# A change to a kernel

A Trainium2 kernel in raw Bass. Each change is traced through the code before it is run; then its result is given, and at the end why.

## The inputs

From the reference program:

~~~python
kernel_name = 'mk_gnn_ffn_d1_gnn_r8_481e9d'
~~~

The reference program's inputs, by name, type and shape:

~~~text
x: float32 [12500, 256]
src: int32 [200000]
dst: int32 [200000]
edge_weight: float32 [200000]
L0_gnn_W1: float32 [256, 256]
L0_gnn_b1: float32 [256]
L0_gnn_W2: float32 [256, 256]
L0_gnn_b2: float32 [256]
L0_ffn_W1: float32 [256, 1024]
L0_ffn_b1: float32 [1024]
L0_ffn_Wg: float32 [1024, 8]
L0_ffn_bg: float32 [8]
L0_ffn_Wd: float32 [8, 1024, 256]
L0_ffn_bd: float32 [8, 256]
~~~

## The kernel

This version passes the check below. Parts that the changes do not touch are left out, as marked.

~~~python
import concourse.bass as bass
from concourse import mybir
from contextlib import ExitStack
P = 128
def bass_gnn_then_routed_ffn(
    nc: bass.Bass,
    x: bass.AP,
    src: bass.AP,
    dst: bass.AP,
    edge_weight: bass.AP,
    gnn_W1: bass.AP,
    gnn_b1: bass.AP,
# ... lines 13 to 21 left out
):
    f32, i32, i16 = mybir.dt.float32, mybir.dt.int32, mybir.dt.int16
    ALU, ACT, AX = mybir.AluOpType, mybir.ActivationFunctionType, mybir.AxisListType
    N, C = x.shape
    E = dst.shape[0]
    HID = ffn_W1.shape[1]
    NX = ffn_Wg.shape[1]
    KC = C // P
    KH = HID // P
    T = 4
    GE = T * P
    W = 96
    SLOTS = 8
    HALF = SLOTS // 2
    ITERS = -(-E // (GE * SLOTS))
    NG = ITERS * SLOTS
    NH = NG // HALF
    NB = -(-N // P)
    LAST = N - (NB - 1) * P
    NPAD = NB * P
    LEAD = 3
    DEPTH = 5
    AGG = NPAD + W
    GCH = -(-NG // P)
    AHEAD = 4
    TBL = NG + AHEAD * HALF
    FULL_ROWS = E // GE
    LAST_EDGES = E - FULL_ROWS * GE
    BODY = (GCH - 1) * P
    TAILG = NG - BODY
    NT = NB + NX - 1
    QB = 4
    RING = 2 * QB
# ... lines 55 to 58 left out
    PG = P + NX
    PERB = 512 // PG
    FUSED = 2 * PERB
# ... lines 62 to 75 stand in the diff
    ctx = ExitStack()
    with ctx:
        def sb(name, shape, dt=f32):
            return ctx.enter_context(nc.sbuf_tensor(name, shape, dt))
        def ps(name, shape):
            return ctx.enter_context(nc.psum_tensor(name, shape, f32))
        def sem(name):
            return ctx.enter_context(nc.semaphore(name))
        aggT = sb("aggT", [P, KC, AGG])
        rows = sb("rows", [P, SLOTS, T, C])
        tdst = sb("tdst", [P, T, TBL])
        twgt = sb("twgt", [P, T, TBL])
        tsrc = sb("tsrc", [P, T, TBL], i16)
        idx = sb("idx", [P, AHEAD, HALF, T], i32)
        S = sb("S", [P, HALF, T, W])
        Sov = sb("Sov", [P, T, W])
# ... lines 92 to 98 left out
        identg = sb("identg", [P, KH, PG])
        b1col = sb("b1col", [P, KH])
        brow = sb("brow", [P, 2 * C + NX])
        zb = sb("zb", [P, C])
        ident = sb("ident", [P, P])
# ... lines 104 to 114 stand in the diff
        zexp = sb("zexp", [P, C])
        work = sb("work", [P, 16 * C])
        HT = work[:, 0:HID].rearrange("p (k n) -> p k n", k=KH)
        hid = work[:, HID:2 * HID].rearrange("p (k n) -> p k n", k=KH)
        payh = work[:, 2 * HID:3 * HID]
        w0 = 3 * HID
# ... lines 121 to 131 stand in the diff
        iota_w, tnum = iota_p[:, 0:W], iota_p[:, 0:NT]
        node = sb("node", [P, NB])
# ... lines 134 to 141 left out
        rdst_i, rsrc_i, rwgt, rdst, rsrc, rrel = table(0, i32), table(1, i32), table(2), table(3), table(4), table(5)
# ... lines 143 to 170 left out
        pB = ps("pB", [P, 1024])
        pC = ps("pC", [P, 1024])
        pOV = pZ[:, C:C + KC * W]
# ... lines 174 to 177 left out
        def group_sum(u):
            at = u % 2 * C
            return pA[:, u // 2, at:at + KC * W]
        block = ctx.enter_context(nc.Block())
        s_held = {e.engine: sem(f"held_{n}") for n, e in
                  (("sync", nc.sync), ("pool", nc.gpsimd), ("dve", nc.vector), ("act", nc.scalar))}
# ... lines 184 to 208 stand in the diff
        s_gath = [[sem(f"rows_gathered_{l}_{i}") for i in range(SLOTS)] for l in range(2)]
        s_S = [sem(f"S_ready_{l}") for l in range(2)]
        s_mm = [sem(f"group_multiplied_{l}") for l in range(2)]
        s_add = [sem(f"group_added_{l}") for l in range(2)]
        s_ovS = [sem(f"overflow_S_ready_{l}") for l in range(2)]
        s_ovmm = [sem(f"overflow_multiplied_{l}") for l in range(2)]
        s_ovadd = [sem(f"overflow_added_{l}") for l in range(2)]
# ... lines 216 to 224 left out
        s_h1st = sem("h1_stored")
# ... lines 226 to 264 left out
        def need(eng, semaphore, value):
            if isinstance(value, int) and value < 1:
                return
            eng.wait_ge(semaphore, value)
        def hold(eng, semaphore, value):
            if isinstance(value, int) and value < 1:
                return
            eng.wait_ge(semaphore, value)
            if not isinstance(value, int):
                eng.sem_inc(s_held[eng.engine], 1)
        class Steps:
            def __init__(self, eng, semaphore):
                self.eng, self.sem, self.base, self.n = eng, semaphore, 0, 0
            def then(self, ins, own=False):
                self.n += 1
                ins.then_inc(self.sem, 1)
                (hold if own else need)(self.eng, self.sem, self.base + self.n)
# ... lines 282 to 284 left out
        def runs(eng, count):
            yield 0
            with eng.Fori(1, count - 1) as i:
                yield i
            yield count - 1
# ... lines 290 to 293 left out
        def half_flags(eng, h):
            v = eng.value_load(regs[0:1, bass.ds(h, 1), 0], min_val=0, max_val=(1 << 17) - 1)
            return v >> 16, (v >> 8) & 255, v & 255
        def overflow_windows(eng, g):
            ws = eng.value_load(wins[0:1, bass.ds(g, 1), 0], min_val=0, max_val=NG * P)
            we = eng.value_load(wins[0:1, bass.ds(g, 1), 1], min_val=0, max_val=NG * P)
            return ws, we
        def ticks(eng, start, end, tick):
            with eng.If(start < end):
                with eng.Fori(start, end) as j:
                    tick(nc.s_assert_within(j, 0, NB - 1, skip_runtime_bounds_check_because=
# ... lines 305 to 346 stand in the diff
            for at, frm in ((0, gnn_b1), (C, gnn_b2), (2 * C, ffn_bg)):
                n = frm.shape[0]
# ... lines 349 to 352 left out
            sp.sem_inc(s_free[0], 1)
# ... lines 354 to 398 left out
        def _(pool):
# ... lines 400 to 407 left out
            pool.affine_select(out=flip[:, :], in_=ones[:, :], compare_op=ALU.is_equal, fill=0.0, base=-(P - 1),
                               pattern=[[1, P]], channel_multiplier=1).then_inc(s_const, 1)
            pool.affine_select(out=upto[:, :], in_=zeros[:, 0, :], compare_op=ALU.is_gt, fill=-1.0, base=0,
                               pattern=[[1, P]], channel_multiplier=-1).then_inc(s_const, 1)
            for t in (tdst, twgt, tsrc):
                pool.memset(t[:, :, NG:TBL], 0.0).then_inc(s_tbl_clear, 1)
            for to, pattern, base, per_lane in ((woff, [[W, KWIN + 1]], 0, 0),
                                                (prefer, [[-1, NX]], NX, 0), (iota_p, [[1, P]], 0, 0),
# ... lines 416 to 449 stand in the diff
                hold(pool, s_ids, t + 1)
                pool.indirect_dma_start(payx[:, q, :], None, pay_d,
                                        bass.IndirectOffsetOnAxis(ids[:, r:r + 1], 0)).then_inc(s_pg[q], 16)
            def scatter(t, q, r):
                hold(pool, s_o, t + 3)
                pool.indirect_dma_start(out, bass.IndirectOffsetOnAxis(ids[:, r:r + 1], 0), obuf[:, q, :],
                                        None, bounds_check=N - 1, oob_is_err=False).then_inc(s_out[q], 16)
# ... lines 457 to 466 left out
        def _(act):
            def copy_table(n):
                c = n % GCH
# ... lines 470 to 502 stand in the diff
                hold(act, s_z[layer], j + 1)
                act.activation(stage[:, :, :], aggT[:, :, block_of(j)],
                               ACT.Copy).then_inc(s_stage[layer], 1)
            def exponent(layer, j):
                act.wait_ge(s_zb[layer], j + 2)
                act.wait_ge(s_elu[layer], j + 1)
                act.activation(zneg[:, :], zb[:, :], ACT.Relu, scale=-1.0).then_inc(s_zneg[layer], 1)
                act.wait_ge(s_zneg[layer], j + 1)
                act.activation(zexp[:, :], zneg[:, :], ACT.Exp, scale=-1.0).then_inc(s_zexp[layer], 1)
            def tick1(j, h):
                if flows(0, j):
                    stage_block(0, j, h)
                exponent(0, j)
                if flows(0, j):
                    hold(act, s_stage[0], j + 2)
                    act.activation(aggT[:, :, block_of(j)], zeros[:, :, :], ACT.Copy).then_inc(s_blkclear, 1)
            def tick2(j, h):
# ... lines 520 to 531 left out
                act.activation(payh[:, FUSED * P:], pT[:, C:C + (KH - FUSED) * P], ACT.Copy).then_inc(s_payc, 1)
                if flows(4, j):
                    act.wait_ge(s_hb, j + 2)
                    act.wait_ge(s_log, j + 2)
# ... lines 536 to 544 stand in the diff
                        ticks(act, start, end, lambda j: (tick1, tick2)[layer](j, h))
                _, start, end = half_flags(act, NH)
# ... lines 547 to 553 left out
            GATE, NUM = per_node(4), per_node(12)
# ... lines 555 to 564 left out
            def copy_half(t, b2):
                act.wait_ge(s_eT, t + 1)
                act.wait_ge(s_y, t + 1)
                act.activation(HTx[:, b2, 0:KH // 2, :],
                               (pB, pC)[b2][:, 0:512].rearrange("p (k n) -> p k n", k=KH // 2),
                               ACT.Copy).then_inc(s_eTa, 1)
# ... lines 571 to 574 left out
        @block.vector
        def _(dve):
# ... lines 577 to 600 stand in the diff
                tc.then(v.tensor_scalar(Qi, Di, 5, None, ALU.arith_shift_right))
                tc.then(v.tensor_copy(Q, Qi))
                tc.then(v.tensor_scalar(D, Q, 21846.0, None, ALU.mult))
# ... lines 604 to 653 stand in the diff
            tc.then(v.tensor_copy(NVf[:, 0:NG], pROW[1]))
            tc.then(v.tensor_scalar(HIr[:, 0:NG], NVf[:, 0:NG], float(W), float(W - 1), ALU.mult, ALU.add))
# ... lines 656 to 669 left out
            tc.then(v.tensor_reduce(A[:, 0:NH], HIr[:, 0:NG].rearrange("o (h g) -> o h g", g=HALF),
                                    axis=AX.X, op=ALU.max))
# ... lines 672 to 674 left out
                A, B, d = B, A, 2 * d
            tc.then(v.tensor_copy(R[:, 0:NH], A[:, 1:NH + 1]))
            tc.then(v.tensor_scalar(R[:, 0:NH], R[:, 0:NH], 7, None, ALU.arith_shift_right))
            tc.then(v.tensor_copy(A[:, 0:NH], R[:, 0:NH]))
            tc.then(v.tensor_scalar(A[:, 0:NH], A[:, 0:NH], -1.0, float(NB - 1), ALU.mult, ALU.add))
            tc.then(v.tensor_scalar(B[:, 0:NH], tnum[0:1, 0:NH], float(LEAD), None, ALU.add))
            tc.then(v.tensor_tensor(A[:, 0:NH], A[:, 0:NH], B[:, 0:NH], ALU.min))
            INC4, STA4 = (a[:, 0:NG].rearrange("o (h g) -> o h g", g=HALF) for a in (INC, STA))
            tc.then(v.tensor_tensor(FL, INC4[:, :, HALF - 1], STA4[:, :, 0], ALU.subtract))
            tc.then(v.tensor_scalar(FL, FL, 1.0, 65536.0, ALU.min, ALU.mult))
            tc.then(v.memset(FLX[:, NH:NH + 1], 0.0))
            tc.then(v.tensor_tensor(FLX[:, 1:NH + 1], FLX[:, 1:NH + 1], A[:, 0:NH], ALU.add))
# ... lines 687 to 693 stand in the diff
            for sm in (s_zb[0], s_zb[1], s_xn2, s_hb, s_elu[0], s_elu[1], s_var2, s_xTc, s_lg):
                dve.sem_inc(sm, 1)
            dve.sem_inc(s_o, 2)
            dve.wait_ge(s_const, NCONST)
            dve.wait_ge(s_tcopied, 3 * GCH)
            dve.wait_ge(s_tbl_clear, 3)
            dve.wait_ge(s_regs, 1)
            dve.wait_ge(s_aggclear, 2)
            def build_S(layer, g, half):
                dve.wait_ge(s_mm[layer], g + (SLOTS - HALF + 1))
                for t in range(T):
                    last = v.tensor_scalar(S[:, half, t, :], iota_w[:, :], tdst[:, t, bass.ds(g, 1)],
                                           twgt[:, t, bass.ds(g, 1)], ALU.is_equal, ALU.mult)
                last.then_inc(s_S[layer], 1)
# ... lines 708 to 725 left out
            def bases_of(h, u):
                pair = dve.value_load(regs[0:1, bass.ds(h, 1), 1 + u // 2], min_val=0,
                                      max_val=(1 << 2 * PACK) - 1)
                return [nc.s_assert_within(one, 0, N - 1, skip_runtime_bounds_check_because=
                                           "a dst is below the number of nodes")
                        for one in (pair & ((1 << PACK) - 1), pair >> PACK)]
            def wide_groups(layer, h):
                hold(dve, s_add[layer], HALF * h + HALF)
                for u in range(0, HALF, 2):
# ... lines 735 to 751 stand in the diff
                dve.wait_ge(s_elu[layer], j + 1)
                v.tensor_tensor(zb[:, :], pZ[:, 0:C], brow[:, layer * C:(layer + 1) * C], ALU.add)\
                 .then_inc(s_zb[layer], 1)
            def elu(layer, j, to):
                dve.wait_ge(s_zexp[layer], j + 2)
                v.tensor_scalar(zexp[:, :], zexp[:, :], -1.0, None, ALU.add).then_inc(s_eln[layer], 1)
# ... lines 758 to 762 left out
            def tick1(j):
                z_biased(0, j)
                elu(0, j, hout).then_inc(s_elu[0], 1)
# ... lines 766 to 775 left out
            def tick2(j):
# ... lines 777 to 796 left out
                if flows(1, j):
# ... lines 798 to 800 left out
                    v.tensor_tensor(x1, zb[:, :], xb, ALU.add).then_inc(s_elu[1], 1)
                    dve.wait_ge(s_elu[1], j + 2)
                    bc.then(v.bn_stats(bstat[:, :], x1), own=True)
                    v.bn_aggr(bmv[:, :], bstat[:, :]).then_inc(s_var2, 1)
            for layer in range(2):
                if layer:
                    dve.wait_ge(s_blkclear, NB)
                    dve.wait_ge(s_w, 8 * 16)
                    for s in range(SLOTS):
                        dve.wait_ge(s_gath[0][s], 16 * T * ITERS)
                    for at in range(AHEAD):
                        stage_idx(layer, at, at)
                    tc.then(v.memset(pC[:, :], 0.0))
# ... lines 814 to 827 stand in the diff
                if layer == 0:
                    tick1(NB)
# ... lines 830 to 836 left out
            DL, EX, SC, OH, CNT, INC, PL = (gate(n) for n in range(7))
            MX, EM, SM, RS, GATE, SMX, VAL, AT, FARV, PLACE, TIL, LAN, NUM = (per_node(n) for n in range(13))
# ... lines 839 to 858 left out
            HB = NB // 2
# ... lines 860 to 939 left out
            dve.wait_ge(s_out[0], 16 * (NT // QB))
            output(NT - 1, 0)
        @block.tensor
        def _(pe):
            mm = nc.tensor.matmul
# ... lines 945 to 950 stand in the diff
                at = NG - c * P - cnt
                for to, vector in zip(pROW, (gvec(0), gvec(3))):
# ... lines 953 to 971 stand in the diff
            for sm in (s_xT, s_hT, s_z[0], s_z[1], s_log, s_hback):
                pe.sem_inc(sm, 1)
            pe.sem_inc(s_y, 2)
            def products(slot, Sx, to, semaphore):
                for k in range(KC):
                    for t in range(T):
                        last = mm(to[:, k * W:(k + 1) * W], rows[:, slot, t, k * P:(k + 1) * P], Sx[:, t, :],
                                  start=(t == 0), stop=(t == T - 1))
                last.then_inc(semaphore, 1)
# ... lines 981 to 987 left out
            def tick1(j):
                z_part(0, j)
            def tick2(j):
# ... lines 991 to 1007 left out
                if flows(3, j):
                    pe.wait_ge(s_hb, j + 2)
                    for m in range(KH):
                        for k in range(KC):
                            last = mm(pB[:, m * P:(m + 1) * P], w1[:, k, m * P:(m + 1) * P], xnT[:, k, :],
                                      start=(k == 0), stop=(k == KC - 1))
                    last.then_inc(s_hT, 1)
                if flows(0, j):
                    z_part(1, j)
                if flows(2, j):
                    pe.wait_ge(s_xn2, j + 2)
                    pe.wait_ge(s_payc, j + 2)
# ... lines 1020 to 1055 stand in the diff
            pe.wait_ge(s_payc, NB + DEPTH + 1)
            pe.wait_ge(s_hb, NB + 5)
            HB = NB // 2
            for to, what in ((pB, upto), (pC, ones)):
                for n in range(2):
                    last = mm(to[:, n * 512:n * 512 + HB * NX], what[:, :],
# ... lines 1062 to 1115 left out
~~~

## The check

Each version is built for the chip and then run in the instruction-level simulator with its race detector on. The run must end, and the outputs must be finite and agree with the reference within bounds. A version can fail by a data race, a semaphore race, a deadlock, NaN or inf, wrong values, a read of memory that it has not written, or a refusal by the build. The simulator fills memory that was never written with NaN and refuses most reads of bytes that still belong to an earlier tile.

## Change 1, to the kernel above

~~~diff
--- before.py
+++ after.py
@@ -62,14 +62,16 @@
     EPS = 1e-5
     PACK = 14
     KWIN = (N - 1) // W
-    LNC = NB // T
-    LNI = LNC // SLOTS
-    LNB = 4
-    LTAIL = NB - LNC * T
+    LNT = 7
+    LNR = LNT * P
+    LNC = NB // LNT
+    RAWI = LNC // 2
+    LNSHORT = LNC * LNR - N
     assert NH - 1 + LEAD >= NB
     assert SLOTS == 2 * HALF and HALF == 4 and NB < 256 and NPAD < (1 << PACK)
     assert NB % (2 * LB) == 0 and C + (KH - FUSED) * P <= 512 and 0 < TAILG <= 32 and FULL_ROWS > BODY
-    assert LNC == LNI * SLOTS and SLOTS % LNB == 0 and 3 * GCH <= LNC and LTAIL == 2 and NT % RING == 1 and NH < P
+    assert NB == LNC * LNT and LNC == 2 * RAWI and RAWI % 2 == 1 and LNC == 14 and NT % RING == 1 and NH < P
+    assert ITERS % 2 == 1 and ITERS > RAWI + 2
     xn_d = nc.dram_tensor("xn_scratch", [N, C], f32, kind="Internal").ap()
     h1_d = nc.dram_tensor("h1_scratch", [NPAD, C], f32, kind="Internal").ap()
     pay_d = nc.dram_tensor("pay_scratch", [NPAD, PAY], f32, kind="Internal").ap()
@@ -104,11 +106,6 @@
         flip = sb("flip", [P, P])
         ones = sb("ones", [P, P])
         upto = sb("upto", [P, P])
-        stats = sb("stats", [P, LNB, T, 6])
-        mv = sb("mv", [P, LNB, T, 2])
-        std = sb("std", [P, LNB, T])
-        rstd = sb("rstd", [P, LNB, T])
-        nmr = sb("nmr", [P, LNB, T])
         zeros = sb("zeros", [P, KC, P])
         stage = sb("stage", [P, KC, P])
         zneg = sb("zneg", [P, C])
@@ -121,11 +118,29 @@
         xnT = work[:, w0:w0 + C].rearrange("p (k n) -> p k n", k=KC)
         xn2, x1, xb = (work[:, w0 + C * n:w0 + C * (n + 1)] for n in (1, 2, 3))
         hout = payh[:, 0:C]
+        xc = [work[:, at:at + LNT * C].rearrange("p (t c) -> p t c", t=LNT) for at in (0, 2 * HID + C)]
+        assert LNT * C <= 2 * HID and 2 * HID + C + LNT * C <= 16 * C
         bstat = sb("bstat", [P, 6])
         bmv = sb("bmv", [P, 2])
         bstd = sb("bstd", [P, 2])
         lgpart = sb("lgpart", [P, 2, NX])
         LG = sb("LG", [P, NB + DEPTH + 1, NX])
+        lgflat = LG[:, :, :].rearrange("p b e -> p (b e)")
+        lg0 = 0
+        def of_logits(*shape):
+            nonlocal lg0
+            n = 1
+            for d in shape:
+                n *= d
+            lg0 += n
+            assert lg0 <= (NB + DEPTH + 1) * NX
+            return lgflat[:, lg0 - n:lg0]
+        stats = of_logits(SLOTS, T, 6).rearrange("p (s t k) -> p s t k", s=SLOTS, t=T)
+        mv = of_logits(SLOTS, T, 2).rearrange("p (s t k) -> p s t k", s=SLOTS, t=T)
+        std, rstd, nmr = (of_logits(SLOTS, T).rearrange("p (s t) -> p s t", s=SLOTS) for _ in range(3))
+        xstats = of_logits(LNT, 6).rearrange("p (t k) -> p t k", t=LNT)
+        xmv = of_logits(LNT, 2).rearrange("p (t k) -> p t k", t=LNT)
+        xstd, xrstd, xnmr = (of_logits(LNT) for _ in range(3))
         epsc = sb("epsc", [P, 1])
         prefer = sb("prefer", [P, NX])
         iota_p = sb("iota_p", [P, P])
@@ -184,25 +199,31 @@
         s_const = sem("constants_ready")
         NCONST = 10
         s_rows_clear = sem("edge_rows_padded")
-        s_rows = sem("edge_rows_loaded")
+        s_rows = [sem(f"edge_rows_loaded_{n}") for n in ("src", "dst", "weight")]
         s_w = sem("weights_loaded")
         s_tchain = sem("dve_table_step")
         s_float = sem("edge_rows_float")
+        s_rel = sem("edge_rows_relative")
         s_tT = sem("table_transposed")
         s_tcopied = sem("table_copied")
         s_gvec = sem("group_vectors_ready")
         s_grow = sem("group_rows_ready")
         s_regs = sem("register_table_ready")
         s_tbl_clear = sem("tables_cleared")
-        s_xin = [sem(f"x_loaded_{i}") for i in range(SLOTS)]
-        s_xst = [sem(f"xn_stored_{i}") for i in range(SLOTS)]
-        s_ln = sem("dve_layernorm_step")
-        s_var = sem("variance_ready")
-        s_std = sem("std_ready")
-        s_nmr = sem("layernorm_scales_ready")
-        s_nd = sem("normalised_by_dve")
-        s_na = sem("normalised_by_act")
-        s_np = sem("normalised_by_pool")
+        s_st = sem("row_statistics_taken")
+        s_var = sem("row_variance_ready")
+        s_std = sem("row_std_ready")
+        s_rstd = sem("row_rstd_ready")
+        s_nmr = sem("row_scales_ready")
+        s_na = sem("rows_normalised")
+        s_xin = sem("x_chunk_loaded")
+        s_xs = sem("x_chunk_statistics_taken")
+        s_xvar = sem("x_chunk_variance_ready")
+        s_xstd = sem("x_chunk_std_ready")
+        s_xrstd = sem("x_chunk_rstd_ready")
+        s_xnmr = sem("x_chunk_scales_ready")
+        s_xna = sem("x_chunk_normalised")
+        s_xst = sem("x_chunk_stored")
         s_aggclear = sem("aggT_cleared")
         s_blkclear = sem("aggT_block_cleared")
         s_idx = [sem(f"indices_staged_{l}") for l in range(2)]
@@ -305,42 +326,22 @@
                                             "the table's last end is the number of blocks"))
         @block.sync
         def _(sp):
-            def x_chunk(c):
-                return x[bass.ds(c * (T * P), T * P), :].rearrange("(p t) f -> p t f", t=T)
-            def xn_chunk(c):
-                return xn_d[bass.ds(c * (T * P), T * P), :].rearrange("(p t) f -> p t f", t=T)
-            XAHEAD = SLOTS - 2
-            for c in range(4):
-                sp.dma_start(rows[:, c, :, :], x_chunk(c)).then_inc(s_xin[c], 16)
+            tables = ((rsrc_i, src, s_rows[0]), (rdst_i, dst, s_rows[1]), (rwgt, edge_weight, s_rows[2]))
+            def body(to, frm, done):
+                sp.dma_start(to[:, 0:GCH - 1, :],
+                             frm[0:BODY * GE].rearrange("(c p e) -> p c e", p=P, e=GE)).then_inc(done, 16)
+            def tail(to, frm, done):
+                sp.dma_start(to[0:FULL_ROWS - BODY, GCH - 1, :],
+                             frm[BODY * GE:FULL_ROWS * GE].rearrange("(p e) -> p e", e=GE)).then_inc(done, 16)
+                sp.dma_start(to[FULL_ROWS - BODY:FULL_ROWS - BODY + 1, GCH - 1, 0:LAST_EDGES],
+                             frm[FULL_ROWS * GE:E].rearrange("(a e) -> a e", a=1)).then_inc(done, 16)
+            body(*tables[0])
+            body(*tables[1])
             sp.wait_ge(s_rows_clear, 3)
-            for to, frm in ((rdst_i, dst), (rsrc_i, src), (rwgt, edge_weight)):
-                sp.dma_start(to[:, 0:GCH - 1, :],
-                             frm[0:BODY * GE].rearrange("(c p e) -> p c e", p=P, e=GE)).then_inc(s_rows, 16)
-                sp.dma_start(to[0:FULL_ROWS - BODY, GCH - 1, :],
-                             frm[BODY * GE:FULL_ROWS * GE].rearrange("(p e) -> p e", e=GE)).then_inc(s_rows, 16)
-                sp.dma_start(to[FULL_ROWS - BODY:FULL_ROWS - BODY + 1, GCH - 1, 0:LAST_EDGES],
-                             frm[FULL_ROWS * GE:E].rearrange("(a e) -> a e", a=1)).then_inc(s_rows, 16)
-            for c in range(4, XAHEAD):
-                sp.dma_start(rows[:, c, :, :], x_chunk(c)).then_inc(s_xin[c], 16)
-            for i in runs(sp, LNI):
-                for s in range(SLOTS):
-                    c = SLOTS * i + s
-                    to = (s + XAHEAD) % SLOTS
-                    if not isinstance(i, int) or c + XAHEAD <= LNC:
-                        need(sp, s_xst[to], 16 * (i + 1 if s >= 2 else i))
-                        if isinstance(i, int) and c + XAHEAD == LNC:
-                            sp.dma_start(rows[:, to, 0, :], x[LNC * T * P:(NB - 1) * P, :]).then_inc(s_xin[to], 16)
-                            sp.dma_start(rows[0:LAST, to, 1, :], x[(NB - 1) * P:N, :]).then_inc(s_xin[to], 16)
-                        else:
-                            sp.dma_start(rows[:, to, :, :], x_chunk(c + XAHEAD)).then_inc(s_xin[to], 16)
-                    sp.wait_ge(s_nd, c + 1)
-                    sp.wait_ge(s_na, c + 1)
-                    sp.wait_ge(s_np, c + 1)
-                    sp.dma_start(xn_chunk(c), rows[:, s, :, :]).then_inc(s_xst[s], 16)
-            sp.wait_ge(s_nd, LNC + 1)
-            sp.wait_ge(s_na, LNC + 1)
-            sp.dma_start(xn_d[LNC * T * P:(NB - 1) * P, :], rows[:, 0, 0, :]).then_inc(s_xst[0], 16)
-            sp.dma_start(xn_d[(NB - 1) * P:N, :], rows[0:LAST, 0, 1, :]).then_inc(s_xst[0], 16)
+            tail(*tables[0])
+            tail(*tables[1])
+            body(*tables[2])
+            tail(*tables[2])
             for to, frm in ((wg1, gnn_W1), (wg2, gnn_W2), (w1, ffn_W1),
                             (identg[:, :, P:PG], ffn_Wg)):
                 sp.dma_start(to[:, :, :], frm.rearrange("(k p) n -> p k n", p=P)).then_inc(s_w, 16)
@@ -416,34 +417,36 @@
                                                 (node, [[P, NB]], 0, 1)):
                 pool.iota(to[:, :], pattern, base=base, channel_multiplier=per_lane,
                           allow_small_or_imprecise_dtypes=True).then_inc(s_const, 1)
-            for i in runs(pool, LNI):
-                for s in range(SLOTS):
-                    c = SLOTS * i + s
-                    hold(pool, s_nmr, c + 1)
-                    pool.tensor_scalar(rows[:, s, T - 1, :], rows[:, s, T - 1, :], mv[:, s % LNB, T - 1, 0:1],
-                                       rstd[:, s % LNB, T - 1:T], ALU.subtract, ALU.mult).then_inc(s_np, 1)
-            for layer, source in ((0, xn_d), (1, h1_d)):
-                if layer == 0:
-                    pool.wait_ge(s_xst[0], 16 * (LNI + 2))
-                    for s in range(1, SLOTS):
-                        pool.wait_ge(s_xst[s], 16 * LNI)
-                else:
-                    pool.wait_ge(s_h1st, 16 * NB)
-                def iteration(i, par):
-                    for s in range(SLOTS):
-                        g = SLOTS * i + s
-                        if s % HALF == 0:
-                            hold(pool, s_idx[layer], 2 * i + s // HALF + 1)
-                        hold(pool, s_mm[layer], g + 1)
-                        for t in range(T):
-                            at = idx[:, 2 * par + s // HALF, s % HALF, t:t + 1]
-                            pool.indirect_dma_start(rows[:, s, t, :], None, source,
-                                                    bass.IndirectOffsetOnAxis(at, 0))\
-                                .then_inc(s_gath[layer][s], 16)
-                with pool.Fori(0, ITERS // 2) as q:
-                    for par in range(2):
-                        iteration(2 * q + par, par)
-                iteration(ITERS - 1, (ITERS - 1) % 2)
+            def gathers(layer, source, i, par, half):
+                for u in range(HALF):
+                    s = half * HALF + u
+                    if u == 0:
+                        hold(pool, s_idx[layer], 2 * i + half + 1)
+                    hold(pool, s_mm[layer], SLOTS * i + s + 1)
+                    for t in range(T):
+                        at = idx[:, 2 * par + half, u, t:t + 1]
+                        pool.indirect_dma_start(rows[:, s, t, :], None, source,
+                                                bass.IndirectOffsetOnAxis(at, 0))\
+                            .then_inc(s_gath[layer][s], 16)
+            def iteration(layer, source, i, par):
+                for half in range(2):
+                    gathers(layer, source, i, par, half)
+            with pool.Fori(0, RAWI // 2) as q:
+                for par in range(2):
+                    iteration(0, x, 2 * q + par, par)
+            iteration(0, x, RAWI - 1, (RAWI - 1) % 2)
+            gathers(0, x, RAWI, RAWI % 2, 0)
+            pool.wait_ge(s_xst, 16 * LNC + 1)
+            gathers(0, xn_d, RAWI, RAWI % 2, 1)
+            with pool.Fori((RAWI + 1) // 2, ITERS // 2) as q:
+                for par in range(2):
+                    iteration(0, xn_d, 2 * q + par, par)
+            iteration(0, xn_d, ITERS - 1, (ITERS - 1) % 2)
+            pool.wait_ge(s_h1st, 16 * NB)
+            with pool.Fori(0, ITERS // 2) as q:
+                for par in range(2):
+                    iteration(1, h1_d, 2 * q + par, par)
+            iteration(1, h1_d, ITERS - 1, (ITERS - 1) % 2)
             pool.wait_ge(s_payst, 16 * NB)
             pool.wait_ge(s_x1st, 16 * NB)
             def gather(t, q, r):
@@ -470,33 +473,15 @@
                 cnt = P if c < GCH - 1 else TAILG
                 act.wait_ge(s_tT, n + 1)
                 at = NG - c * P - cnt
-                act.activation((tdst, tsrc, twgt)[n // GCH][:, :, at:at + cnt],
+                act.activation((tsrc, tdst, twgt)[n // GCH][:, :, at:at + cnt],
                                pB[:, (n % 2) * 512:(n % 2 + 1) * 512].rearrange("p (t g) -> p t g", t=T)[:, :, 0:cnt],
                                ACT.Copy).then_inc(s_tcopied, 1)
-            def root(c, par, n):
-                act.wait_ge(s_var, c + 1)
-                act.activation(std[:, par, 0:n], mv[:, par, 0:n, 1], ACT.Sqrt, bias=epsc[:, :]).then_inc(s_std, 1)
-            def normalise(c, slot, par, n):
-                act.wait_ge(s_nmr, c + 1)
-                for t in range(1, max(n - 1, 2)):
-                    last = act.activation(rows[:, slot, t, :], rows[:, slot, t, :], ACT.Identity,
-                                          bias=nmr[:, par, t:t + 1], scale=rstd[:, par, t:t + 1])
-                last.then_inc(s_na, 1)
-            for i in runs(act, LNI):
-                for s in range(SLOTS):
-                    c = SLOTS * i + s
-                    root(c, s % LNB, T)
-                    if isinstance(c, int) and c >= LNC - 3 * GCH:
-                        copy_table(c - (LNC - 3 * GCH))
-                    if not (isinstance(c, int) and c == 0):
-                        normalise(c - 1, (s - 1) % SLOTS, (s - 1) % LNB, T)
-            root(LNC, 0, LTAIL)
-            normalise(LNC - 1, SLOTS - 1, LNB - 1, T)
-            normalise(LNC, 0, 0, LTAIL)
-            act.wait_ge(s_tcopied, 3 * GCH)
+            for n in range(3 * GCH):
+                copy_table(n)
             act.wait_ge(s_const, NCONST)
             act.wait_ge(s_grow, 1)
-            act.activation(aggT[:, 1, :], zeros[:, 0, 0:1].to_broadcast([P, AGG]), ACT.Copy).then_inc(s_aggclear, 1)
+            act.wait_ge(s_tcopied, 3 * GCH)
+            act.activation(aggT[:, 0, :], zeros[:, 0, 0:1].to_broadcast([P, AGG]), ACT.Copy).then_inc(s_aggclear, 1)
             act.wait_ge(s_regs, 1)
             def stage_block(layer, j, h):
                 act.wait_ge(s_add[layer], HALF * h + HALF)
@@ -536,9 +521,59 @@
                     act.activation(HT, hid, ACT.Gelu).then_inc(s_gelu, 1)
             for sm in (s_stage[0], s_zexp[0], s_stage[1], s_zexp[1], s_std2, s_gelu, s_payc):
                 act.sem_inc(sm, 1)
+            def chunk_rows(c):
+                at = c * LNR - ((c + 3) >> 4) * LNSHORT - ((c + 2) >> 4) * LNR
+                return bass.ds(at if isinstance(c, int) else nc.s_assert_within(
+                    at, 0, N - LNR, skip_runtime_bounds_check_because="the last chunk ends at the last row"), LNR)
+            def load_chunk(c, buf):
+                act.dma_start(xc[buf], x[chunk_rows(c), :].rearrange("(p t) f -> p t f", t=LNT)).then_inc(s_xin, 16)
+            def row_root(pair, s):
+                act.wait_ge(s_var, pair + 1)
+                act.activation(std[:, s:s + 2, :], mv[:, s:s + 2, :, 1], ACT.Sqrt, bias=epsc[:, :]).then_inc(s_std, 1)
+            def row_normalise(pair, s):
+                act.wait_ge(s_nmr, pair + 1)
+                for n in range(2):
+                    for t in range(T):
+                        last = act.activation(rows[:, s + n, t, :], rows[:, s + n, t, :], ACT.Identity,
+                                              bias=nmr[:, s + n, t:t + 1], scale=rstd[:, s + n, t:t + 1])
+                    last.then_inc(s_na, 1)
+            def chunk_root(c):
+                act.wait_ge(s_xvar, c + 1)
+                act.activation(xstd[:, :], xmv[:, :, 1], ACT.Sqrt, bias=epsc[:, :]).then_inc(s_xstd, 1)
+            def chunk_normalise(c, buf):
+                act.wait_ge(s_xnmr, c + 1)
+                for t in range(LNT):
+                    last = act.activation(xc[buf][:, t, :], xc[buf][:, t, :], ACT.Identity,
+                                          bias=xnmr[:, t:t + 1], scale=xrstd[:, t:t + 1])
+                last.then_inc(s_xna, 1)
+            def chunk_store(c, buf):
+                hold(act, s_xna, c + 1)
+                hold(act, s_xst, 16 * c + 1)
+                act.dma_start(xn_d[chunk_rows(c), :].rearrange("(p t) f -> p t f", t=LNT), xc[buf])\
+                   .then_inc(s_xst, 16)
+            load_chunk(0, 0)
+            act.sem_inc(s_xst, 1)
+            for pair in range(HALF // 2):
+                row_root(pair, 2 * pair)
+            for pair in range(HALF // 2):
+                row_normalise(pair, 2 * pair)
+            with act.Fori(0, RAWI) as i:
+                for half in range(2):
+                    h = 2 * i + half
+                    _, start, end = half_flags(act, h)
+                    ticks(act, start, end, lambda j: tick1(j, h))
+                    ahead = (1 - half) * HALF
+                    row_root(2 * h + 2, ahead)
+                    row_normalise(2 * h + 2, ahead)
+                    chunk_root(h)
+                    row_root(2 * h + 3, ahead + 2)
+                    row_normalise(2 * h + 3, ahead + 2)
+                    chunk_normalise(h, half)
+                    chunk_store(h, half)
+                    load_chunk(h + 1, 1 - half)
             act.preload_act_table(ACT.Exp)
             for layer in range(2):
-                with act.Fori(0, ITERS) as i:
+                with act.Fori(0 if layer else RAWI, ITERS) as i:
                     for half in range(2):
                         h = 2 * i + half
                         _, start, end = half_flags(act, h)
@@ -577,24 +612,34 @@
             v = nc.vector
             tc = Steps(dve, s_tchain)
             tc.then(v.memset(epsc[:, :], EPS))
-            dve.wait_ge(s_const, 4)
-            v.tensor_copy(identg[:, :, 0:P], ident[:, :].unsqueeze(1).to_broadcast([P, KH, P])).then_inc(s_const, 1)
+            v.memset(aggT[:, 1, :], 0.0).then_inc(s_aggclear, 1)
+            def stage_idx(layer, h, at):
+                to = idx[:, bass.ds(at, 1), :, :].rearrange("p a g t -> p (a g) t")
+                v.tensor_copy(to, tsrc[:, :, bass.ds(h * HALF, HALF)].rearrange("p t g -> p g t"))\
+                 .then_inc(s_idx[layer], 1)
             def tables():
-                dve.wait_ge(s_rows, 9 * 16)
                 parts = ((P, slice(0, GCH - 1)), (TAILG, slice(GCH - 1, GCH)))
+                dve.wait_ge(s_rows[0], 3 * 16)
                 for n, c in parts:
                     v.tensor_copy(rsrc[0:n, c, :], rsrc_i[0:n, c, :]).then_inc(s_float, 1)
+                dve.wait_ge(s_rows[1], 3 * 16)
+                for n, c in parts:
                     tc.then(v.tensor_copy(rdst[0:n, c, :], rdst_i[0:n, c, :]))
                 LO, HI, D, Q = gvec(0), gvec(1), gvec(2), gvec(3)
                 Di, Qi, NVi = gvec(5, i32), gvec(6, i32), gvec(7, i32)
                 tc.then(v.memset(flat[:, 6 * RW:6 * RW + 2 * GCH], 0.0))
                 for n, c in parts:
-                    v.tensor_reduce(LO[0:n, c], rdst[0:n, c, :], axis=AX.X, op=ALU.min)
-                    tc.then(v.tensor_reduce(HI[0:n, c], rdst[0:n, c, :], axis=AX.X, op=ALU.max))
+                    tc.then(v.tensor_reduce(LO[0:n, c], rdst[0:n, c, :], axis=AX.X, op=ALU.min))
+                dve.wait_ge(s_tcopied, GCH)
+                dve.wait_ge(s_tbl_clear, 3)
+                for at in range(AHEAD):
+                    stage_idx(0, at, at)
                 for c in range(GCH):
                     n = P if c < GCH - 1 else TAILG
                     v.tensor_scalar(rrel[0:n, c, :], rdst[0:n, c, :], LO[0:n, c:c + 1], None, ALU.subtract)\
-                     .then_inc(s_float, 1)
+                     .then_inc(s_rel, 1)
+                for n, c in parts:
+                    tc.then(v.tensor_reduce(HI[0:n, c], rdst[0:n, c, :], axis=AX.X, op=ALU.max))
                 assert W == 96
                 tc.then(v.tensor_tensor(D, HI, LO, ALU.subtract))
                 tc.then(v.tensor_copy(Di, D))
@@ -604,50 +649,9 @@
                 tc.then(v.tensor_copy(Di, D))
                 tc.then(v.tensor_scalar(NVi, Di, 16, None, ALU.arith_shift_right))
                 v.tensor_copy(Q, NVi).then_inc(s_gvec, 1)
-            lnc = Steps(dve, s_ln)
-            def statistics(c, slot, par, n):
-                for t in range(n):
-                    last = v.bn_stats(stats[:, par, t, :], rows[:, slot, t, :])
-                lnc.then(last, own=True)
-                for t in range(n):
-                    last = v.bn_aggr(mv[:, par, t, :], stats[:, par, t, :])
-                last.then_inc(s_var, 1)
-            def scales(c, slot, par, n):
-                dve.wait_ge(s_std, c + 1)
-                lnc.then(v.reciprocal(rstd[:, par, 0:n], std[:, par, 0:n]))
-                v.scalar_tensor_tensor(out=nmr[:, par, 0:n], in0=mv[:, par, 0:n, 0], scalar=-1.0,
-                                       in1=rstd[:, par, 0:n], op0=ALU.mult, op1=ALU.mult).then_inc(s_nmr, 1)
-                v.tensor_scalar(rows[:, slot, 0, :], rows[:, slot, 0, :], mv[:, par, 0, 0:1], rstd[:, par, 0:1],
-                                ALU.subtract, ALU.mult).then_inc(s_nd, 1)
-            for i in runs(dve, LNI):
-                if isinstance(i, int) and i == 1:
-                    tables()
-                first_chunk = isinstance(i, int) and i == 0
-                lnc.base, lnc.n = 0 if first_chunk else 2 * SLOTS * i - 1, 0
-                for s in range(SLOTS):
-                    c = SLOTS * i + s
-                    dve.wait_ge(s_xin[s], 16 * (i + 1))
-                    need(dve, s_na, c - (LNB - 1))
-                    need(dve, s_np, c - (LNB - 1))
-                    statistics(c, s, s % LNB, T)
-                    if s or not first_chunk:
-                        scales(c - 1, (s - 1) % SLOTS, (s - 1) % LNB, T)
-            lnc.base, lnc.n = 2 * LNC - 1, 0
-            dve.wait_ge(s_xin[0], 16 * (LNI + 2))
-            dve.wait_ge(s_na, LNC - (LNB - 1))
-            dve.wait_ge(s_np, LNC - (LNB - 1))
-            statistics(LNC, 0, 0, LTAIL)
-            scales(LNC - 1, SLOTS - 1, LNB - 1, T)
-            scales(LNC, 0, 0, LTAIL)
-            def stage_idx(layer, h, at):
-                to = idx[:, bass.ds(at, 1), :, :].rearrange("p a g t -> p (a g) t")
-                v.tensor_copy(to, tsrc[:, :, bass.ds(h * HALF, HALF)].rearrange("p t g -> p g t"))\
-                 .then_inc(s_idx[layer], 1)
-            dve.wait_ge(s_tcopied, 3 * GCH)
-            for at in range(AHEAD):
-                stage_idx(0, at, at)
-            dve.wait_ge(s_grow, 1)
-            v.memset(aggT[:, 0, :], 0.0).then_inc(s_aggclear, 1)
+            tables()
+            dve.wait_ge(s_const, 4)
+            v.tensor_copy(identg[:, :, 0:P], ident[:, :].unsqueeze(1).to_broadcast([P, KH, P])).then_inc(s_const, 1)
             dve.wait_ge(s_grow, 1)
             LOr, HIr, NVf, INC, STA = grow(1, i32), grow(0), grow(2), grow(3), grow(4)
             tc.then(v.tensor_copy(LOr[:, 0:NG], pROW[0]))
@@ -687,7 +691,7 @@
             tc.then(v.scalar_tensor_tensor(out=FLX[:, 2:NH + 1], in0=A[:, 0:NH - 1], scalar=256.0,
                                            in1=FLX[:, 2:NH + 1], op0=ALU.mult, op1=ALU.add))
             tc.then(v.tensor_copy(regs[0:1, :, 0], FLX))
-            tc.then(v.memset(work[:, :], 0.0))
+            tc.then(v.memset(work[:, LNT * C:2 * HID + C], 0.0))
             tc.then(v.memset(pZ[:, :], 0.0))
             tc.then(v.memset(pT[:, 0:C], 0.0))
             v.memset(bmv[:, :], 1.0).then_inc(s_regs, 1)
@@ -735,17 +739,48 @@
                     bases = bases_of(h, u)
                     for n in range(2):
                         overflow(layer, HALF * h + u + n, bases[n])
-            def edges_half(layer, h):
-                for u in range(0, HALF, 2):
-                    g = HALF * h + u
-                    bases = bases_of(h, u)
-                    dve.wait_ge(s_mm[layer], g + 2 + SLOTS)
-                    for n in range(2):
-                        hold(dve, s_add[layer], g + n + HALF)
-                        to = aggT[:, :, bass.ds(bases[n], W)]
-                        v.tensor_tensor(to, to, group_sum(u + n).rearrange("p (k n) -> p k n", k=KC), ALU.add)\
-                         .then_inc(s_add[layer], 1)
-                        build_S(layer, g + n + HALF, u + n)
+            def edges_pair(layer, h, u):
+                g = HALF * h + u
+                bases = bases_of(h, u)
+                dve.wait_ge(s_mm[layer], g + 2 + SLOTS)
+                for n in range(2):
+                    hold(dve, s_add[layer], g + n + HALF)
+                    to = aggT[:, :, bass.ds(bases[n], W)]
+                    v.tensor_tensor(to, to, group_sum(u + n).rearrange("p (k n) -> p k n", k=KC), ALU.add)\
+                     .then_inc(s_add[layer], 1)
+                    build_S(layer, g + n + HALF, u + n)
+            def row_statistics(pair, s, value):
+                for n in range(2):
+                    dve.wait_ge(s_gath[0][s + n], value)
+                    for t in range(T):
+                        last = v.bn_stats(stats[:, s + n, t, :], rows[:, s + n, t, :])
+                last.then_inc(s_st, 1)
+                hold(dve, s_st, pair + 1)
+                for n in range(2):
+                    for t in range(T):
+                        last = v.bn_aggr(mv[:, s + n, t, :], stats[:, s + n, t, :])
+                last.then_inc(s_var, 1)
+            def row_scales(pair, s):
+                dve.wait_ge(s_std, pair + 1)
+                v.reciprocal(rstd[:, s:s + 2, :], std[:, s:s + 2, :]).then_inc(s_rstd, 1)
+                dve.wait_ge(s_rstd, pair + 1)
+                v.scalar_tensor_tensor(out=nmr[:, s:s + 2, :], in0=mv[:, s:s + 2, :, 0], scalar=-1.0,
+                                       in1=rstd[:, s:s + 2, :], op0=ALU.mult, op1=ALU.mult).then_inc(s_nmr, 1)
+            def chunk_statistics(c, buf):
+                dve.wait_ge(s_xin, 16 * (c + 1))
+                for t in range(LNT):
+                    last = v.bn_stats(xstats[:, t, :], xc[buf][:, t, :])
+                last.then_inc(s_xs, 1)
+                hold(dve, s_xs, c + 1)
+                for t in range(LNT):
+                    last = v.bn_aggr(xmv[:, t, :], xstats[:, t, :])
+                last.then_inc(s_xvar, 1)
+            def chunk_scales(c):
+                dve.wait_ge(s_xstd, c + 1)
+                v.reciprocal(xrstd[:, :], xstd[:, :]).then_inc(s_xrstd, 1)
+                dve.wait_ge(s_xrstd, c + 1)
+                v.scalar_tensor_tensor(out=xnmr[:, :], in0=xmv[:, :, 0], scalar=-1.0, in1=xrstd[:, :],
+                                       op0=ALU.mult, op1=ALU.mult).then_inc(s_xnmr, 1)
             def z_biased(layer, j):
                 dve.wait_ge(s_z[layer], j + 1)
                 dve.wait_ge(s_zexp[layer], j + 1)
@@ -814,14 +849,37 @@
                 dve.sem_inc(s_add[layer], HALF)
                 for u in range(HALF):
                     build_S(layer, u, u)
-                with dve.Fori(0, ITERS) as i:
+                if layer == 0:
+                    for pair in range(HALF // 2):
+                        row_statistics(pair, 2 * pair, 16 * T)
+                    for pair in range(HALF // 2):
+                        row_scales(pair, 2 * pair)
+                    with dve.Fori(0, RAWI) as i:
+                        for half in range(2):
+                            h = 2 * i + half
+                            ahead, value = (1 - half) * HALF, (i + half + 1) * (16 * T)
+                            ovf, start, end = half_flags(dve, h)
+                            with dve.If(ovf > 0):
+                                wide_groups(0, h)
+                            row_statistics(2 * h + 2, ahead, value)
+                            ticks(dve, start, end, tick1)
+                            edges_pair(0, h, 0)
+                            row_scales(2 * h + 2, ahead)
+                            chunk_statistics(h, half)
+                            row_statistics(2 * h + 3, ahead + 2, value)
+                            edges_pair(0, h, 2)
+                            chunk_scales(h)
+                            row_scales(2 * h + 3, ahead + 2)
+                            stage_idx(0, h + AHEAD, (i & 1) * 2 + half)
+                with dve.Fori(0 if layer else RAWI, ITERS) as i:
                     for half in range(2):
                         h = 2 * i + half
                         ovf, start, end = half_flags(dve, h)
                         with dve.If(ovf > 0):
                             wide_groups(layer, h)
                         ticks(dve, start, end, (tick1, tick2)[layer])
-                        edges_half(layer, h)
+                        for u in range(0, HALF, 2):
+                            edges_pair(layer, h, u)
                         stage_idx(layer, h + AHEAD, (i & 1) * 2 + half)
                 _, start, end = half_flags(dve, NH)
                 ticks(dve, start, end, (tick1, tick2)[layer])
@@ -945,6 +1003,20 @@
             for layer in range(2):
                 pe.sem_inc(s_mm[layer], SLOTS)
             pe.wait_ge(s_const, 4)
+            def transposed(n, rowtable, c):
+                cnt = P if c < GCH - 1 else TAILG
+                need(pe, s_tcopied, n - 1)
+                for t in range(T):
+                    at = (n % 2) * 512 + t * P
+                    last = mm(pB[:, at:at + cnt], rowtable[0:cnt, c, t * P:(t + 1) * P],
+                              flip[0:cnt, P - cnt:P], start=True, stop=True)
+                last.then_inc(s_tT, 1)
+            pe.wait_ge(s_float, 2)
+            for c in range(GCH):
+                transposed(c, rsrc, c)
+            for c in range(GCH):
+                pe.wait_ge(s_rel, c + 1)
+                transposed(GCH + c, rrel, c)
             pe.wait_ge(s_gvec, 1)
             for c in range(GCH):
                 cnt = P if c < GCH - 1 else TAILG
@@ -953,19 +1025,9 @@
                     last = mm(to[:, at:at + cnt], vector[0:cnt, c:c + 1], flip[0:cnt, P - cnt:P],
                               start=True, stop=True)
             last.then_inc(s_grow, 1)
-            pe.wait_ge(s_float, 2 + GCH)
-            pe.wait_ge(s_rows, 9 * 16)
-            n = 0
-            for rowtable in (rrel, rsrc, rwgt):
-                for c in range(GCH):
-                    cnt = P if c < GCH - 1 else TAILG
-                    need(pe, s_tcopied, n - 1)
-                    for t in range(T):
-                        at = (n % 2) * 512 + t * P
-                        last = mm(pB[:, at:at + cnt], rowtable[0:cnt, c, t * P:(t + 1) * P],
-                                  flip[0:cnt, P - cnt:P], start=True, stop=True)
-                    last.then_inc(s_tT, 1)
-                    n += 1
+            pe.wait_ge(s_rows[2], 3 * 16)
+            for c in range(GCH):
+                transposed(2 * GCH + c, rwgt, c)
             pe.wait_ge(s_tcopied, 3 * GCH)
             pe.wait_ge(s_regs, 1)
             pe.wait_ge(s_const, NCONST)
@@ -1020,36 +1082,42 @@
                     for k in range(KC):
                         last = nc.tensor.transpose(pT[:, k * P:(k + 1) * P], xn2[:, k * P:(k + 1) * P], ident[:, :])
                     last.then_inc(s_xT, 1)
-            def wide_groups(layer, i, h, half):
+            def rows_ready(layer, i, h, u, half, raw):
+                if raw:
+                    pe.wait_ge(s_na, HALF * h + u + 1)
+                else:
+                    pe.wait_ge(s_gath[layer][half * HALF + u], 16 * T * (i + 1))
+            def half_of(layer, i, half, raw, tick):
+                h = 2 * i + half
+                ovf, start, end = half_flags(pe, h)
+                with pe.If(ovf > 0):
+                    for u in range(HALF):
+                        ws, we = overflow_windows(pe, HALF * h + u)
+                        with pe.If(ws < we):
+                            with pe.Fori(ws, we) as w:
+                                rows_ready(layer, i, h, u, half, raw)
+                                pe.wait_ge(s_ovS[layer], w + 1)
+                                products(half * HALF + u, Sov, pOV, s_ovmm[layer])
+                            pe.wait_ge(s_ovadd[layer], we)
                 for u in range(HALF):
-                    s = half * HALF + u
-                    ws, we = overflow_windows(pe, HALF * h + u)
-                    with pe.If(ws < we):
-                        with pe.Fori(ws, we) as w:
-                            pe.wait_ge(s_gath[layer][s], 16 * T * (i + 1))
-                            pe.wait_ge(s_ovS[layer], w + 1)
-                            products(s, Sov, pOV, s_ovmm[layer])
-                        pe.wait_ge(s_ovadd[layer], we)
-            def edges_half(layer, i, h, half):
-                for u in range(HALF):
-                    s, g = half * HALF + u, HALF * h + u
-                    pe.wait_ge(s_gath[layer][s], 16 * T * (i + 1))
+                    g = HALF * h + u
+                    rows_ready(layer, i, h, u, half, raw)
                     pe.wait_ge(s_S[layer], g + 1)
                     if u % 2 == 0:
                         pe.wait_ge(s_add[layer], g + 2)
-                    products(s, S[:, u, :, :], group_sum(u), s_mm[layer])
+                    products(half * HALF + u, S[:, u, :, :], group_sum(u), s_mm[layer])
+                ticks(pe, start, end, tick)
             pe.wait_ge(s_w, 8 * 16)
-            for layer in range(2):
-                with pe.Fori(0, ITERS) as i:
+            with pe.Fori(0, RAWI) as i:
+                for half in range(2):
+                    half_of(0, i, half, True, tick1)
+            pe.wait_ge(s_na, HALF * (LNC + 1))
+            for layer, tick in ((0, tick1), (1, tick2)):
+                with pe.Fori(0 if layer else RAWI, ITERS) as i:
                     for half in range(2):
-                        h = 2 * i + half
-                        ovf, start, end = half_flags(pe, h)
-                        with pe.If(ovf > 0):
-                            wide_groups(layer, i, h, half)
-                        edges_half(layer, i, h, half)
-                        ticks(pe, start, end, (tick1, tick2)[layer])
+                        half_of(layer, i, half, False, tick)
                 _, start, end = half_flags(pe, NH)
-                ticks(pe, start, end, (tick1, tick2)[layer])
+                ticks(pe, start, end, tick)
             for j in range(NB, NB + DEPTH):
                 tick2(j)
             pe.wait_ge(s_oh, 1)
~~~

### Trace

1. The diff, in order.
- Constants: LNT, LNR, LNC, RAWI, LNSHORT and new asserts.
- The old statistics tiles go. `xc[0]` and `xc[1]` are views of `work`, and the statistics become views of `LG`.
- Semaphores: `s_rows` is split in three; `s_rel`, `s_st`, `s_x*` and `s_na` are new.
- SP: loads of x and stores of xn go; edge rows load per table.
- Pool: the LN share goes. Raw gathers read `x`, then `xn_d`.
- ACT: tables tsrc first, clear of `aggT[:,0]`, chunk loads, roots, normalises and stores, and a raw loop.
- DVE: early clear of `aggT[:,1]`, new table order, shorter `work` memset, row and chunk statistics.
- PE: `transposed`, `rows_ready`, `half_of`.

2. Sizes. The old asserts give LTAIL == 2 and LNC == 8·LNI; the new ones give NB = 14·7 = 98. LNR = 896, RAWI = 7, and LNSHORT = 12544 − N, below 128. `chunk_rows`: for c ≤ 12 both shifts are 0. At c = 13, (16>>4) = 1 gives 11648 − LNSHORT, ending at N. At c = 14 both shifts are 1 and the same start results. No access is out of bounds. Chunks 12 and 13 overlap in `xn_d`; `hold(act, s_xst, 16 * c + 1)` puts store 13 after store 12, so the overlap is ordered.

3. Placement. The asserts put `xc[0]` at columns 0 to 7C of `work`, within 2·HID, and `xc[1]` from 2·HID+C. `hout` is `payh[:, 0:C]`, columns 2·HID to 2·HID+C, between them. DVE zeroes 7C to 2·HID+C. Are the other columns written before layer 1? Each chunk DMA fills all 128 partitions by 7C, and both buffers are loaded. Statistics in LG take 192+64+96+42+14+21 = 429 columns; with NX = 8 LG has 104·8 = 832, and the assert inside `of_logits` guards it.

4. Tables. PE waits `s_float` 2 before rsrc, then `s_rel` c+1 for each rrel column, `s_gvec`, and `s_rows[2]` 48 for rwgt. Does ACT clear tables still in use? ACT waits `s_grow` and `s_tcopied` 3·GCH, and DVE's last table operation carries `s_gvec`, ahead of `s_grow`. Closed. DVE clears `aggT[:, 1, :]` with no wait; which half the tables occupy is in left-out lines. The old code cleared both halves before the row computation, so the `grow` rows are in neither. The body DMAs now run ahead of `s_rows_clear`; the extent of pool's padding is left out.

5. Raw gathers. Prologue: DVE takes pairs 0 and 1 with value 16·T. In h = 0 pair 2 reads slots 4, 5 at (0+0+1)·16T; at h = 1 pair 4 reads slots 0, 1 at (0+1+1)·16T, their second gather. At h = 13, i = 6, pairs 28 and 29 read at 8·16T, which pool supplies by `gathers(0, x, RAWI, RAWI % 2, 0)`. Thirty pairs give `s_na` = 60 = `HALF * (LNC + 1)`, which PE awaits before h = 14. h = 15 is gathered from `xn_d` after `s_xst` 225 = 1 + 14·16. Counts agree.

6. Can DVE block at h in `row_statistics(2 * h + 2, …)`? Gathers for h+1 need products of h−1. Those need `s_na` from ACT trip h−2, S built in trip h−2 and `s_add` up to 4h, which starts at 4 and has reached 4h after trip h−2. PE multiplies before its ticks. ACT then follows tick, root, normalise, `chunk_root`, root, normalise, `chunk_normalise`, and DVE's order supplies each: stats, ticks, edges, scales, chunk stats, stats, edges, chunk scales, scales. There is no cycle, at h = 0 or h = 13.

7. Row statistics buffers are reused four pairs later. ACT's read of mv precedes its `s_std`, which DVE awaits. `row_normalise` waits `s_nmr`, after DVE's bn_stats read. PE's `rows_ready` waits `s_na`, so it sees normalised rows. Chunk statistics are single: DVE's rewrite of xrstd waits `s_xstd` h+2, which ACT raises after its own `hold(act, s_xna, h+1)`. Ordered. The waits between reciprocal and scalar_tensor_tensor are present, which the Trainium skill requires for a VectorE read after write.

8. Chunk buffers. Load h+1 goes to buffer 1−half, last used by chunk h−1. ACT has just held `s_xst` at 16h+1, so store h−1 has landed. Load h+1 is issued after `s_xvar` h+1, so DVE has already passed `s_xin` 16(h+1): no two loads share a wait. This holds at h = 0, 6 and 13 as far as reuse goes.

9. Who waits for each load? Loads are 0, then h+1 for h = 0 to 13: chunks 0 to 14, fifteen in all, final `s_xin` = 240. The only waits are `dve.wait_ge(s_xin, 16 * (c + 1))` with c = 0 to 13, at most 224. Load 14 goes to buffer 0, that is `work` columns 0 to 7C. Its completion is awaited by no line. Could another semaphore cover it? `s_xst` 225 counts stores, the last issued before load 14. The Trainium skill's DMA page says two DMAs on one engine or queue are not ordered and that only the completion semaphore proves the data landed. Left-out lines are untouched and would have indexed `s_xin` as a list, so they cannot hold this wait.

10. Who touches these columns afterwards? `HT` is columns 0 to HID and `hid` HID to 2·HID. ACT's `act.activation(HT, hid, ACT.Gelu)` writes HT and reads hid in layer 1, and hid is refilled each tick. In time layer 1 comes long after load 14, yet no semaphore path links that DMA's write with the Gelu. ACT's program order covers the issue of the DMA, not its completion. The write of load 14 is unordered with the Gelu.

11. Weighing. Counts, bounds, gather sources and waits between engines close. What stays open is the unused fifteenth load into `xc[0]`, whose completion nobody awaits while `work` is reused as `HT` and `hid`. A detector that judges by ordering would report it on every schedule; one that judges only by overlap in time might not. The padding extent and the `xb` load lie in left-out lines and carry little weight. The forecast is a data race on `work`.

Verdict before the run: it fails with a data race (chance of passing: 37 in 100).

### Result

The version failed with a data race.

~~~text
RaceCondition: Single-core race (core 0)
READ(iota_p) without proper synchronization with prior op WRITE(iota_p) which is Pool instruction #19, but this READ is only synchronized with Pool instructions through #16.
Prior Instruction I-249 :  PL Iota out=[dt.float32@iota_p_set:[[128, 128], [1, 128]]] pattern=[[1, 128]] base=0 channel_multiplier=0  update:S[constants_ready]++1
Current Instruction I-2843 : DVE TensorScalarPtr wait:S[dve_table_step]>=41 out=[dt.float32@work_set+2560:[[4096, 1], [1, 98]]] in=[dt.float32@iota_p_set:[[128, 1], [1, 98]], 3] op0=AluOpType.add reverse0=False op1=AluOpType.bypass reverse1=False apply_transpose=False is_tensor_scalar_addr=False is_scalar_tensor_tensor=False is_tensor_tensor_scan=False negate_second_output=False  update:S[dve_table_step]++1
~~~

## Trying a fix

The DVE TensorScalarPtr adds LEAD to `tnum[0:1, 0:NH]`, a view of `iota_p`, and writes 98 columns of `work`. The Pool Iota writing `iota_p` is Pool instruction #19; the DVE read is ordered only through Pool #16, likely via `s_tbl_clear` 3. `dve.wait_ge(s_const, 4)` comes before the iotas, and `dve.wait_ge(s_const, NCONST)` comes after the table chain. Previously the layer-norm waits on `s_np` ordered this read; deleting that loop exposed it. A full `s_const` wait is needed before the chain, but after DVE's own `s_const` increment, or DVE would wait for itself. The same kind of missing wait is in step 9: load 14 raises `s_xin` to 240 and nobody waits. ACT needs that wait before layer 1 reuses `work`.

~~~diff
--- before.py
+++ after.py
@@ -572,4 +572,5 @@
                     chunk_store(h, half)
                     load_chunk(h + 1, 1 - half)
+            act.wait_ge(s_xin, 16 * (LNC + 1))
             act.preload_act_table(ACT.Exp)
             for layer in range(2):
@@ -653,4 +654,5 @@
             dve.wait_ge(s_const, 4)
             v.tensor_copy(identg[:, :, 0:P], ident[:, :].unsqueeze(1).to_broadcast([P, KH, P])).then_inc(s_const, 1)
+            dve.wait_ge(s_const, NCONST)
             dve.wait_ge(s_grow, 1)
             LOr, HIr, NVf, INC, STA = grow(1, i32), grow(0), grow(2), grow(3), grow(4)
~~~

The ten `s_const` increments include DVE's own, issued just before the new wait; Pool issues its printed constants before its first gather, so no cycle arises. The fifteen loads give exactly 240 on `s_xin`, and DVE enters layer 1 only after ACT's `s_blkclear`, which also orders its use of `work`. The first race stopped the run before any raw gather, so a further fault in the row or chunk pipeline could still appear; its printed counts and reuse order close, which favours a pass. Chance of passing: 73 in 100.

The patched version passed the check.

The run confirms that the missing `iota_p` order was the reported fault; it was not run on a chip. The patch cures it. DVE's row chain now starts only after all constants, `node` included; a wait just above the `tnum` line would let its earlier steps overlap, so the forecast's "needed before the chain" is too strict: the wait is needed before the read of `iota_p`. The `s_xin` wait was not tested alone. The forecast's "before any raw gather" is unsupported: `tables()` raises `s_idx` four times and `s_mm` starts at SLOTS, so Pool's first gathers could be issued before that read.

## Why change 1 failed

A cross-engine read needs a wait that reaches its writer; the message shows this, and the Trainium skill's architecture page calls unsynchronised access a hazard. In the passing kernel `need(dve, s_np, ...)` and `dve.wait_ge(s_np, LNC - (LNB - 1))` awaited Pool normalisations issued after the iotas. On a chip the order is missing too, but a long DVE chain stands before the read, so actual harm is unclear and not run.

The trace in hindsight. The forecast was right, but by a wrong cause: steps 9 to 11 blamed load 14 into `xc[0]`, while the reported pair is on `iota_p`. Step 11, "waits between engines close", is false. Step 4 followed the tables without asking what the removed `s_np` waits protected. Its "cleared both halves before the row computation" is also false: ACT's clear of `aggT[:, 1, :]` waited for `s_grow` but was not ordered before DVE's row steps. NX = 8 in step 3 follows from the printed shape of `L0_ffn_Wg`, and the assert guards the column count. Step 1 is wrong to call `s_na` and all of `s_x*` new: the old kernel has `s_na`, `s_xin` and `s_xst`, and the change gives them other uses. Step 4's "The body DMAs now run ahead of `s_rows_clear`" holds for src and dst only; the weight body still follows that wait. Load 14 is a real missing wait: `s_xin` ends at 240, the waits at 224. The patched version waits for 16·15 = 240 on ACT; failure without that wait is not run.

To carry over. When a change removes a block whose waits on another engine came late in that engine's program, list the earlier accesses of that engine that those waits also ordered, such as the write of `iota_p`, and find a remaining wait or chain of waits that orders each one before the first access that conflicts with it.
